# A change to a kernel

A Trainium2 kernel in raw Bass. Each change is traced through the code before it is run; then its result is given, and at the end why.

## The inputs

From the reference program:

~~~python
kernel_name = 'mk_xattn_seq_d2_seqx_r4_93c8c7'
~~~

The reference program's inputs, by name, type and shape:

~~~text
x: float32 [4, 512, 320]
ctx_768: float32 [4, 1601, 192]
L0_xattn_n1_g: float32 [320]
L0_xattn_n1_b: float32 [320]
L0_xattn_q1: float32 [320, 320]
L0_xattn_k1: float32 [320, 320]
L0_xattn_v1: float32 [320, 320]
L0_xattn_o1_w: float32 [320, 320]
L0_xattn_o1_b: float32 [320]
L0_xattn_n2_g: float32 [320]
L0_xattn_n2_b: float32 [320]
L0_xattn_q2: float32 [320, 320]
L0_xattn_k2: float32 [192, 320]
L0_xattn_v2: float32 [192, 320]
L0_xattn_o2_w: float32 [320, 320]
L0_xattn_o2_b: float32 [320]
L0_xattn_n3_g: float32 [320]
L0_xattn_n3_b: float32 [320]
L0_xattn_ff_w1: float32 [320, 2560]
L0_xattn_ff_b1: float32 [2560]
L0_xattn_ff_w2: float32 [1280, 320]
L0_xattn_ff_b2: float32 [320]
L1_xattn_n1_g: float32 [320]
L1_xattn_n1_b: float32 [320]
L1_xattn_q1: float32 [320, 320]
L1_xattn_k1: float32 [320, 320]
L1_xattn_v1: float32 [320, 320]
L1_xattn_o1_w: float32 [320, 320]
L1_xattn_o1_b: float32 [320]
L1_xattn_n2_g: float32 [320]
L1_xattn_n2_b: float32 [320]
L1_xattn_q2: float32 [320, 320]
L1_xattn_k2: float32 [192, 320]
L1_xattn_v2: float32 [192, 320]
L1_xattn_o2_w: float32 [320, 320]
L1_xattn_o2_b: float32 [320]
L1_xattn_n3_g: float32 [320]
L1_xattn_n3_b: float32 [320]
L1_xattn_ff_w1: float32 [320, 2560]
L1_xattn_ff_b1: float32 [2560]
L1_xattn_ff_w2: float32 [1280, 320]
L1_xattn_ff_b2: float32 [320]
~~~

## The kernel

This version passes the check below.

~~~python
from contextlib import ExitStack
import concourse.bass as bass
from concourse import mybir
F32 = mybir.dt.float32
F32R = mybir.dt.float32r
ALU = mybir.AluOpType
ACT = mybir.ActivationFunctionType
AX_X = mybir.AxisListType.X
P = 128
B, T, D = 4, 512, 320
L = 2
J, C = 1601, 192
H, DH = 20, 16
F = 4 * D
EPS = 1e-5
HG = 4
G = H // HG
TT = T // P
KC = 3
DC = [(c * P, min(P, D - c * P)) for c in range(KC)]
CC = C // 2
JP = J + 1
JT = (J + P - 1) // P
FM = F // P
N = L * B
STACK = {"q": (0, 1, 0), "k": (0, 0, 1)}
STACK_ROW = (0, DH, 3 * DH)
MAX_ROW = 2 * DH
ROWS = 4 * DH
SPLIT_RING = 3
VROW = H * (DH + 1)
CHUNKS = [(0, 402), (402, 400), (802, 400), (1202, 400)]
TC_CHUNKS = [(k, min(k + 4, JT)) for k in range(0, JT, 4)]
KEY_ROWS = {"S": [P] * TT, "C": [min(P, J - k * P) for k in range(JT)]}
UNITS = {"S": [(p, q, 0, 0, T) for p in range(HG // 2) for q in range(TT)],
         "C": [(p, q, c, n, cols) for p in range(HG // 2) for q in range(TT) for c, (n, cols) in enumerate(CHUNKS)]}
STAGE = {"n1": (0, 2), "n2": (0, 2), "n3": (0, 2), "gelu": (0, 1),
         "t1": (KC, 1), "t2": (KC, 1), "t3": (KC, 1), "q1": (KC, 3), "k1": (KC, 3), "q2": (KC, 3), "v1": (TT, 2),
         "o1": (TT, 3), "o2": (TT, 3), "tc": (2 * len(TC_CHUNKS), 1), "k2": (KC * len(CHUNKS), 2), "v2": (JT, 1),
         "g": (FM, 3), "a": (FM, 3), "ff2": (TT, 5)}
LN_STAGES = ("n1", "n2", "n3")
def quanta(stage):
    fills, each = STAGE[stage]
    return max(fills, 1) * each
def stages_beside(kind, i):
    if kind == "S":
        if i == 0:
            return [], [], [("n1", 1), ("t1", 1), ("q1", 1), ("k1", 1), ("tc", 0), ("k2", 0)]
        if i == 1:
            return [("v1", 1)], [("o1", 0), ("n2", 0), ("t2", 0), ("q2", 0), ("v2", 0)], []
        return [("v2", i - 1)], [(s, i - 2) for s in ("o2", "n3", "t3", "g", "gelu")], []
    if i == N - 1:
        return [("v2", i)], [(s, i - 1) for s in ("o2", "n3", "t3", "g", "gelu", "a", "ff2")], []
    now = [("a", i - 1), ("ff2", i - 1)] if i else []
    then = [("n1", i + 2)] if i + 2 < N else []
    then += [("o1", i + 1), ("tc", i + 1)]
    then += [("t1", i + 2)] if i + 2 < N else []
    then += [("n2", i + 1)]
    then += [(s, i + 2) for s in ("q1", "k1", "v1")] if i + 2 < N else []
    then += [(s, i + 1) for s in ("t2", "q2", "k2")]
    return ([], [], now + then) if i else ([], then, [])
PHASES = [("S", 0), ("S", 1)]
for _i in range(N - 2):
    PHASES += [("C", _i), ("S", _i + 2)]
PHASES += [("C", N - 2), ("C", N - 1)]
BEFORE = [(s, 0) for s in ("n1", "t1", "q1", "k1", "v1")]
BEHIND = [(s, N - 1) for s in ("o2", "n3", "t3", "g", "gelu", "a", "ff2")]
ORDER = BEFORE + [s for kind, i in PHASES for part in stages_beside(kind, i) for s in part] + BEHIND
assert len(set(ORDER)) == len(ORDER) and len(ORDER) == N * len(STAGE)
FILL0, LN0, SPLIT0 = {}, {}, {}
_fills = _splits = 0
for _s, _i in ORDER:
    FILL0[_s, _i] = _fills
    _fills += STAGE[_s][0]
    if _s in ("n1", "n2", "n3"):
        LN0[_s, _i] = len(LN0)
    if _s in ("q1", "k1", "q2", "k2"):
        SPLIT0[_s, _i] = _splits
        _splits += STAGE[_s][0]
def filled(stage, i):
    return FILL0[stage, i] + STAGE[stage][0]
USES = {"a": {"q1": "qkv1", "k1": "qkv1", "v1": "qkv1", "ff2": "ff_w2"}, "o": {"o1": 0, "o2": 1}, "q2": {"q2": 0},
        "kv2": {"k2": 0, "v2": 0}, "b1": {"n1": 0, "n3": 2}, "b2": {"n2": 1}}
LOAD_BEHIND, LOADED = {}, {}
for _w, _of in USES.items():
    _held = _user = None
    _count = 0
    for _s, _i in ORDER:
        if _s in _of:
            if (_of[_s], _i // B) != _held:
                _held, _count = (_of[_s], _i // B), _count + 1
                LOAD_BEHIND.setdefault(_user, []).append((_w, _of[_s], _i // B))
            LOADED[_w, _s, _i] = 16 * _count
            _user = (_s, _i)
class Group:
    def __init__(self, n, kind, i, g, step0, unit0):
        self.n, self.kind, self.i, self.g, self.par = n, kind, i, g, n % 2
        self.rows, self.units = KEY_ROWS[kind], UNITS[kind]
        self.kt, self.keys = len(self.rows), T if kind == "S" else JP
        self.step0, self.unit0 = step0, unit0
        self.end = step0 + self.kt
GROUPS = []
for _kind, _i in PHASES:
    for _g in range(G):
        _q = GROUPS[-1] if GROUPS else None
        GROUPS.append(Group(len(GROUPS), _kind, _i, _g, _q.end if _q else 0, _q.unit0 + len(_q.units) if _q else 0))
STEP = [(q, k) for q in GROUPS for k in range(q.kt)]
LAST_OF = {(q.kind, q.i): q for q in GROUPS}
def shares(total, parts):
    return [total * (k + 1) // parts - total * k // parts for k in range(parts)]
BEATS, QUANTA, UNITS_AT, TURN_AT = {}, {}, {}, {}
for _kind, _i in PHASES:
    _own = [q for q in GROUPS if (q.kind, q.i) == (_kind, _i)]
    _second, _behind, _any = (sum(quanta(s) for s, _ in part) for part in stages_beside(_kind, _i))
    _rest = _behind or _any
    _weights = [1] * G
    if _kind == "S":
        _weights = [2, 2, 2, 2, 6] if _i != 1 else [3, 3, 3, 1, 3]
    elif _i == N - 2:
        _weights = [1, 1, 1, 1, 0]
    _sum = 0
    for _q, _w in zip(_own, _weights):
        _next = GROUPS[_q.n + 1] if _q.n + 1 < len(GROUPS) else None
        _per = 8 if _kind == "S" and _next and _next.kind == "C" else 4
        _n = BEATS[_q.n] = _per * _q.kt
        _part = _rest * (_sum + _w) // sum(_weights) - _rest * _sum // sum(_weights)
        _sum += _w
        if _q.g == 0 and _behind:
            QUANTA[_q.n] = [0] * _per + shares(_second, _per) + [0] * _per + shares(_part, _n - 3 * _per)
        else:
            QUANTA[_q.n] = shares(_part, _n)
        if _next:
            _from, _to = (7, _n - 5) if _kind == "C" else (4, _n - 3)
            UNITS_AT[_q.n] = [0] * _from + shares(len(_next.units), _to - _from) + [0] * (_n - _to)
            TURN_AT[_q.n] = _n - 2
        else:
            UNITS_AT[_q.n], TURN_AT[_q.n] = [0] * _n, None
def blocks_kernel(nc, x, ctx_in, w, out):
    es = ExitStack()
    with es:
        def sb(name, shape, dt=F32):
            return es.enter_context(nc.sbuf_tensor(name, shape, dt))
        def sem(name):
            return es.enter_context(nc.semaphore(name))
        w_a = sb("w_a", [P, FM * D])
        w3 = w_a[:, 0:3 * KC * D].rearrange("p (i c n) -> p i c n", i=3, c=KC)
        wff2 = w_a[:, :].rearrange("p (m n) -> p m n", m=FM)
        wo = sb("wo", [P, G, D])
        w_q2 = sb("w_q2", [P, KC, D])
        w_kv2 = sb("w_kv2", [CC, 2, 2, D])
        brow = sb("brow", [P, 2, D])
        gcol = sb("gcol", [P, L, 3, 2, KC])
        b1col = sb("b1col", [P, L, 2, FM])
        wsq = {"q1": w3[:, 0], "k1": w3[:, 1], "v1": w3[:, 2], "q2": w_q2}
        X = sb("X", [P, B, TT, D])
        hT = sb("hT", [P, KC, T])
        stats = sb("stats", [P, TT, 6])
        mv = sb("mv", [P, 2, TT, 2])
        rstd = sb("rstd", [P, 2, 2, TT])
        cT_all = sb("cT", [P, 2, JP])
        cT, MXT = cT_all[0:CC], cT_all[CC:CC + 2 * HG, 0, 0:T]
        OA = {"S": sb("OA1", [P, G, T]), "C": sb("OA2", [P, G, T])}
        V = {"S": sb("V1", [P, TT * VROW + DH]), "C": sb("V2", [P, JT * VROW + DH])}
        KS = sb("KS", [P, 2, 2, JP], F32R)
        QS = sb("QS", [P, 2, 2, T], F32R)
        ET = sb("ET", [P, 2, HG, T])
        OU = sb("OU", [P, T])
        SH = sb("SH", [P, T])
        SUMS = sb("SUMS", [2 * 32, 2, 32])
        mx = sb("mx", [P, TT, HG, len(CHUNKS)])
        nm = sb("nm", [P, TT, HG])
        MS = sb("MS", [P, TT, 16], F32R)
        MS8 = MS[:, :, 0:2 * HG].rearrange("p t (h s) -> p t h s", s=2)
        uT = sb("uT", [P, FM * T])
        CT = uT[:, 0:JT * C].rearrange("p (k c) -> p k c", k=JT)
        WH = uT[:, 8 * T:10 * T].rearrange("p (a n) -> p a n", a=2)
        HN = uT[:, 5 * T:5 * T + TT * D].rearrange("p (t n) -> p t n", t=TT)
        wff1 = sb("wff1", [P, 2, KC, P])
        WS = sb("WS", [P, 2, 2, KC, P], F32R)
        HS = sb("HS", [P, 2, KC, T], F32R)
        HS_flat = HS[:, :, :, :].rearrange("p s c n -> p (s c) n")
        ident = sb("ident", [P, P])
        identr = sb("identr", [P, P], F32R)
        minus_half = sb("minus_half", [P, TT])
        pd = [es.enter_context(nc.psum_tensor(f"pd{i}", [P, 2, 512], F32)) for i in range(2)]
        pr = [es.enter_context(nc.psum_tensor(f"pr{i}", [P, 512], F32)) for i in range(2)]
        po = es.enter_context(nc.psum_tensor("po", [P, 512], F32))
        pf = es.enter_context(nc.psum_tensor("pf", [P, 512], F32))
        scr = {(k, i): nc.dram_tensor(f"scr_{k}_{i}", (H, ROWS, JP if k == "k2" else T), F32, kind="Internal").ap()
               for k in ("q1", "k1", "q2", "k2") for i in range(2)}
        inverses = nc.dram_tensor("inverses", (HG, T), F32, kind="Internal").ap()
        def high_tile(j, rows, cols):
            return HS_flat[0:rows, 2 * (j % SPLIT_RING), 0:cols]
        def low_tile(j, rows, cols):
            return HS_flat[0:rows, 2 * (j % SPLIT_RING) + 1, 0:cols]
        def whole_tile(j, rows, cols):
            return WH[0:rows, j % 2, 0:cols]
        def values(q, k, m, h):
            at = k * VROW + (q.g * HG + h) * (DH + 1)
            return V[q.kind][0:m, at:at + 32]
        zeroed = sem("zeroed")
        consts = sem("consts")
        identr_set = sem("identr_set")
        scratch_set = [sem(f"scratch_set{i}") for i in range(2)]
        x_in = sem("x_in")
        small_in = sem("small_in")
        w_in = {k: sem("w_in_" + k) for k in USES}
        ctx_in_sem = sem("ctx_loaded")
        wff1_in = [sem(f"wff1_in{i}") for i in range(2)]
        w_high = sem("w_high")
        w_low = sem("w_low")
        h_high = sem("h_high")
        h_low = sem("h_low")
        fill_ready = sem("fill_ready")
        fill_free = sem("fill_free")
        low_done = sem("low_done")
        stored = [sem(f"stored{i}") for i in range(SPLIT_RING)]
        stats_done = sem("stats_done")
        mean_done = sem("mean_done")
        var_done = sem("var_done")
        rstd_done = sem("rstd_done")
        norm_done = sem("norm_done")
        bias_done = sem("bias_done")
        gelu_done = sem("gelu_done")
        staged = [sem(f"staged{i}") for i in range(2)]
        unit_ready = sem("unit_ready")
        unit_free = sem("unit_free")
        max_steps = sem("max_steps")
        turned = sem("turned")
        max_copied = sem("max_copied")
        max_placed = sem("max_placed")
        score_ready = sem("score_ready")
        score_free = sem("score_free")
        weighed = sem("weighed")
        sums_out = sem("sums_out")
        sums_placed = sem("sums_placed")
        inverted = sem("inverted")
        inverse_stored = sem("inverse_stored")
        inverse_spread = sem("inverse_spread")
        divided = sem("divided")
        x_stored = sem("x_stored")
        block = es.enter_context(nc.Block())
        ZEROED = 3
        CONSTS = 6
        KEY_JOBS = [(c, n, cols) for n, cols in CHUNKS for c in range(KC)]
        ROW_JOBS = [(c, 0, T) for c in range(KC)]
        def jobs(stage):
            return KEY_JOBS if stage == "k2" else ROW_JOBS
        def chunk_no(stage, i, m):
            return i * 2 * FM + (0 if stage == "g" else FM) + m
        def chunk_fill(cc):
            i, c = divmod(cc, 2 * FM)
            return FILL0["g" if c < FM else "a", i] + c % FM
        def turn_of(q, beat):
            return GROUPS[q.n + 1] if beat == TURN_AT[q.n] else None
        def first_unit(q, beat):
            return sum(UNITS_AT[q.n][:beat])
        def behind(q, k, r, per, step, place):
            return GROUPS[q.n - 1] if q.n and k == step and r == {"middle": per // 2, "end": per - 1}[place] else None
        def weighed_at(q, k):
            s = q.step0 + k - 1
            return (s, *STEP[s]) if s >= 0 else None
        @block.sync
        def _(sp):
            def load_weights(which, what, l):
                if which == "a" and what == "qkv1":
                    sp.dma_start(w3, w["qkv1"][l]).then_inc(w_in["a"], 16)
                elif which == "a":
                    sp.dma_start(wff2, w["ff_w2"][l]).then_inc(w_in["a"], 16)
                elif which == "o":
                    sp.dma_start(wo[:, :, :], w["o"][l][:, what]).then_inc(w_in["o"], 16)
                elif which == "q2":
                    sp.dma_start(w_q2[:, :, :], w["q2"][l]).then_inc(w_in["q2"], 16)
                elif which == "kv2":
                    sp.dma_start(w_kv2[:, :, :, :], w["kv2"][l]).then_inc(w_in["kv2"], 16)
                else:
                    sp.dma_start(brow[:, what % 2, :], w["biases"][l:l + 1, what * D:(what + 1) * D].partition_broadcast(P)
                                 ).then_inc(w_in[which], 16)
            def load_context(i):
                full = (JT - 1) * P
                sp.dma_start(CT[:, 0:JT - 1, :], ctx_in[i % B, 0:full, :].rearrange("(t p) c -> p t c", p=P)
                             ).then_inc(ctx_in_sem, 16)
                sp.dma_start(CT[0:J - full, JT - 1, :], ctx_in[i % B, full:J, :]).then_inc(ctx_in_sem, 16)
            def load_chunk(cc):
                i, c = divmod(cc, 2 * FM)
                side, m = (1, c) if c < FM else (0, c - FM)
                if cc >= 2:
                    sp.wait_ge(w_low, cc - 1)
                sp.dma_start(wff1[:, cc % 2, :, :],
                             w["ff_w1"][i // B, m].rearrange("p (c v n) -> p c v n", c=KC, v=2)[:, :, side, :]
                             ).then_inc(wff1_in[cc % 2], 16)
            def store_split(stage, i, f):
                j, (c, n0, cols) = SPLIT0[stage, i] + f, jobs(stage)[f]
                r, m = DC[c]
                sp.wait_ge(low_done, j + 1)
                for s, part in enumerate(STACK[stage[0]]):
                    tile = (low_tile if part else high_tile)(j, m, cols).bitcast(F32)
                    sp.dma_start(scr[stage, i % 2][r // DH:(r + m) // DH, STACK_ROW[s]:STACK_ROW[s] + DH, n0:n0 + cols],
                                 tile).then_inc(stored[j % SPLIT_RING], 16)
            def beside():
                for stage, i in ORDER:
                    fills, each = STAGE[stage]
                    if stage == "n3":
                        for cc in (chunk_no("g", i, 0), chunk_no("g", i, 1)):
                            load_chunk(cc)
                    for f in range(max(fills, 1)):
                        for y in range(each):
                            if y == each - 1 and stage in ("q1", "k1", "q2", "k2"):
                                store_split(stage, i, f)
                            if y == each - 1 and stage in ("g", "a") and chunk_no(stage, i, f) + 2 < (i + 1) * 2 * FM:
                                load_chunk(chunk_no(stage, i, f) + 2)
                            yield
                    for which, what, l in LOAD_BEHIND.get((stage, i), []):
                        if which[0] == "b":
                            sp.wait_ge(bias_done, TT * (LN0[stage, i] + 1))
                        else:
                            sp.wait_ge(fill_ready, filled(stage, i))
                        load_weights(which, what, l)
                    if stage == "tc" and i == 0:
                        sp.wait_ge(fill_ready, filled(stage, i))
                        load_context(1)
                    if stage == "ff2" and i + 2 < N:
                        sp.wait_ge(fill_ready, filled(stage, i))
                        load_context(i + 2)
                    if stage == "ff2" and i // B == L - 1:
                        sp.wait_ge(fill_free, filled(stage, i))
                        sp.dma_start(out[i % B].rearrange("(t p) d -> p t d", p=P), X[:, i % B, :, :]
                                     ).then_inc(x_stored, 16)
            def stage_group(q):
                if q.n >= 2:
                    sp.wait_ge(score_ready, HG * GROUPS[q.n - 2].end)
                if q.g == 0:
                    kinds = ("q1", "k1") if q.kind == "S" else ("q2", "k2")
                    through = max(SPLIT0[k, q.i] + STAGE[k][0] for k in kinds)
                    for s in range(SPLIT_RING):
                        sp.wait_ge(stored[s], 48 * ((through - s + SPLIT_RING - 1) // SPLIT_RING))
                qs, ks = (scr[k + ("1" if q.kind == "S" else "2"), q.i % 2] for k in "qk")
                heads = slice(q.g * HG, q.g * HG + HG)
                sp.dma_start(KS[:, q.par, :, 0:q.keys].bitcast(F32), ks[heads].rearrange("(b e) r n -> (e r) b n", e=2)
                             ).then_inc(staged[q.par], 16)
                sp.dma_start(QS[:, q.par, :, :].bitcast(F32), qs[heads].rearrange("(b e) r n -> (e r) b n", e=2)
                             ).then_inc(staged[q.par], 16)
            def place_maxima(q):
                sp.wait_ge(max_copied, q.n + 1)
                for h in range(HG):
                    row = 64 * (h % 2) + MAX_ROW
                    sp.dma_start(QS[row:row + 2, q.par, h // 2, :].bitcast(F32), MXT[2 * h:2 * h + 2, :]
                                 ).then_inc(max_placed, 16)
            def place_sums(q):
                sp.wait_ge(sums_out, q.n + 1)
                for h in range(HG):
                    row = 32 * h + DH
                    sp.dma_start(SUMS[DH * h:DH * h + DH, 0, :], OU[row:row + 1, :].rearrange("o (a n) -> o a n", a=DH)
                                 ).then_inc(sums_placed, 16)
            def store_inverses(q):
                sp.wait_ge(inverted, q.n + 1)
                sp.dma_start(inverses.rearrange("h (a n) -> (h a) n", n=32), SUMS[:, 1, :]).then_inc(inverse_stored, 16)
            def spread_inverses(q):
                sp.wait_ge(inverse_stored, 16 * (q.n + 1))
                for h in range(HG):
                    sp.dma_start(SH[32 * h:32 * h + DH, :], inverses[h:h + 1, :].partition_broadcast(DH)
                                 ).then_inc(inverse_spread, 16)
            for b in range(B):
                sp.dma_start(X[:, b, :, :], x[b].rearrange("(t p) d -> p t d", p=P)).then_inc(x_in, 16)
                if b == 0:
                    for which, what, l in LOAD_BEHIND[None]:
                        if which in ("a", "b1"):
                            load_weights(which, what, l)
                    for l in range(L):
                        sp.dma_start(gcol[:, l, :, :, :], w["gains"][l]).then_inc(small_in, 16)
                        sp.dma_start(b1col[:, l, :, :], w["ff_b1"][l]).then_inc(small_in, 16)
            sp.wait_ge(consts, CONSTS)
            sp.wait_ge(zeroed, ZEROED)
            for p in range(2):
                for k in ("q", "k"):
                    for which in ("1", "2"):
                        to = scr[k + which, p]
                        n = to.shape[2]
                        ones = ET[0:2, :, :, :].rearrange("p (o a) h n -> p o (a h n)", o=1)
                        zeros = ET[32:32 + DH, :, :, :].rearrange("p (o a) h n -> p o (a h n)", o=1)
                        for r, src, rows in ((MAX_ROW, zeros, DH),) if k == "q" else (
                                (MAX_ROW, ones, 2), (MAX_ROW + 2, zeros, DH - 2)):
                            sp.dma_start(to[:, r:r + rows, :].rearrange("h r n -> r h n"),
                                         src[0:rows, :, 0:n].to_broadcast([rows, H, n])).then_inc(scratch_set[p], 16)
            for which, what, l in LOAD_BEHIND[None]:
                if which not in ("a", "b1"):
                    load_weights(which, what, l)
            load_context(0)
            fill = beside()
            for s in BEFORE:
                for _ in range(quanta(s[0])):
                    next(fill)
            for p in range(2):
                sp.wait_ge(scratch_set[p], 16 * 6)
            stage_group(GROUPS[0])
            place_maxima(GROUPS[0])
            for q in GROUPS:
                if q.n + 1 < len(GROUPS):
                    stage_group(GROUPS[q.n + 1])
                for beat in range(BEATS[q.n]):
                    per = BEATS[q.n] // q.kt
                    k, r = divmod(beat, per)
                    for _ in range(QUANTA[q.n][beat]):
                        next(fill)
                    if behind(q, k, r, per, 0, "end"):
                        place_sums(GROUPS[q.n - 1])
                    if behind(q, k, r, per, 1, "end"):
                        store_inverses(GROUPS[q.n - 1])
                    if behind(q, k, r, per, 2, "middle"):
                        spread_inverses(GROUPS[q.n - 1])
                    if turn_of(q, beat):
                        place_maxima(turn_of(q, beat))
            place_sums(GROUPS[-1])
            store_inverses(GROUPS[-1])
            spread_inverses(GROUPS[-1])
            for _ in fill:
                pass
            sp.wait_ge(x_stored, 16 * B)
            for which, own in w_in.items():
                sp.wait_ge(own, max(n for (k, _, _), n in LOADED.items() if k == which))
            sp.wait_ge(small_in, 16 * 2 * L)
            sp.wait_ge(x_in, 16 * B)
        @block.gpsimd
        def _(pool):
            gp = nc.gpsimd
            gp.memset(ET[:, :, :, :], 0.0).then_inc(zeroed, 1)
            gp.memset(hT[:, :, :], 0.0).then_inc(zeroed, 1)
            gp.memset(MS[:, :, :].bitcast(F32), 0.0).then_inc(zeroed, 1)
            pool.wait_ge(zeroed, ZEROED)
            gp.memset(ET[0:2, :, :, :], 1.0).then_inc(consts, 1)
            gp.memset(minus_half[:, :], -0.5).then_inc(consts, 1)
            gp.memset(SH[:, :], 1.0).then_inc(consts, 1)
            gp.memset(ident[:, :], 0.0).then_inc(identr_set, 1)
            pool.wait_ge(identr_set, 1)
            gp.affine_select(out=ident[:, :], in_=ident[:, :], compare_op=ALU.not_equal, fill=1.0,
                             base=0, pattern=[[-1, P]], channel_multiplier=1).then_inc(consts, 1)
            gp.memset(V["S"][:, :], 1.0).then_inc(consts, 1)
            gp.memset(V["C"][:, :], 1.0).then_inc(consts, 1)
            def split_chunk(cc):
                pool.wait_ge(w_high, cc + 1)
                gp.tensor_tensor(WS[:, cc % 2, 1], wff1[:, cc % 2], WS[:, cc % 2, 0].bitcast(F32), ALU.subtract
                                 ).then_inc(w_low, 1)
            def normalise(stage, i):
                no, s, b = LN0[stage, i], int(stage[1]) - 1, i % B
                pool.wait_ge(mean_done, TT * (no + 1))
                gp.tensor_scalar(rstd[:, no % 2, 0, :], mv[:, no % 2, :, 1], EPS, None, ALU.add).then_inc(var_done, 1)
                pool.wait_ge(var_done, no + 1)
                gp.tensor_tensor(rstd[:, no % 2, 1, :], rstd[:, no % 2, 0, :], minus_half[:, :], ALU.pow
                                 ).then_inc(rstd_done, 1)
                pool.wait_ge(rstd_done, no + 1)
                if FILL0[stage, i]:
                    pool.wait_ge(fill_ready, FILL0[stage, i])
                for t in range(TT):
                    gp.tensor_scalar(HN[:, t, :], X[:, b, t, :], mv[:, no % 2, t, 0:1], rstd[:, no % 2, 1, t:t + 1],
                                     ALU.subtract, ALU.mult).then_inc(norm_done, 1)
                buffer = "b2" if stage == "n2" else "b1"
                pool.wait_ge(w_in[buffer], LOADED[buffer, stage, i])
                for t in range(TT):
                    pool.wait_ge(norm_done, TT * no + t + 1)
                    gp.tensor_tensor(X[:, b, t, :], X[:, b, t, :], brow[:, s % 2, :], ALU.add).then_inc(bias_done, 1)
            def beside():
                for stage, i in ORDER:
                    fills, each = STAGE[stage]
                    if stage in LN_STAGES:
                        normalise(stage, i)
                    if stage == "n3":
                        for m in range(2):
                            split_chunk(chunk_no("g", i, m))
                    for f in range(max(fills, 1)):
                        for y in range(each):
                            if y == each - 1 and stage in ("q1", "k1", "q2", "k2"):
                                j, (c, _, cols) = SPLIT0[stage, i] + f, jobs(stage)[f]
                                m = DC[c][1]
                                pool.wait_ge(fill_free, FILL0[stage, i] + f + 1)
                                gp.tensor_tensor(low_tile(j, m, cols), whole_tile(j, m, cols),
                                                 high_tile(j, m, cols).bitcast(F32), ALU.subtract).then_inc(low_done, 1)
                            if y == each - 1 and stage == "t3":
                                pool.wait_ge(h_high, KC * i + f + 1)
                                gp.tensor_tensor(HS[:, 1, f, :], hT[:, f, :], HS[:, 0, f, :].bitcast(F32), ALU.subtract
                                                 ).then_inc(h_low, 1)
                            if y == each - 1 and stage in ("g", "a") and chunk_no(stage, i, f) + 2 < (i + 1) * 2 * FM:
                                split_chunk(chunk_no(stage, i, f) + 2)
                            yield
            def divide(q):
                pool.wait_ge(inverse_spread, 16 * HG * (q.n + 1))
                if q.i:
                    pool.wait_ge(fill_ready, filled("o1" if q.kind == "S" else "o2", q.i - 1))
                gp.tensor_tensor(OA[q.kind][:, q.g, :], OU[:, :], SH[:, :], ALU.mult).then_inc(divided, 1)
            fill = beside()
            for s in BEFORE:
                for _ in range(quanta(s[0])):
                    next(fill)
            for q in GROUPS:
                for beat in range(BEATS[q.n]):
                    per = BEATS[q.n] // q.kt
                    k, r = divmod(beat, per)
                    for _ in range(QUANTA[q.n][beat]):
                        next(fill)
                    if behind(q, k, r, per, 2, "end"):
                        divide(GROUPS[q.n - 1])
            divide(GROUPS[-1])
            for _ in fill:
                pass
        @block.scalar
        def _(act):
            copy, activation = nc.scalar.copy, nc.scalar.activation
            act.wait_ge(small_in, 16 * 2 * L)
            def split_chunk(cc):
                act.wait_ge(wff1_in[cc % 2], 16 * (cc // 2 + 1))
                if cc >= 2:
                    act.wait_ge(fill_ready, chunk_fill(cc - 2) + 1)
                copy(WS[:, cc % 2, 0], wff1[:, cc % 2]).then_inc(w_high, 1)
            def take(stage, i, f):
                no, l = FILL0[stage, i] + f, i // B
                if stage in ("o1", "o2", "a", "ff2"):
                    if stage == "a" and chunk_no(stage, i, f) + 2 < (i + 1) * 2 * FM:
                        split_chunk(chunk_no(stage, i, f) + 2)
                    return
                act.wait_ge(fill_ready, no + 1)
                if stage in ("t1", "t2", "t3"):
                    s, m = int(stage[1]) - 1, DC[f][1]
                    activation(hT[0:m, f, :], pf[0:m, :], ACT.Identity, scale=gcol[0:m, l, s, 0, f:f + 1],
                               bias=gcol[0:m, l, s, 1, f:f + 1]).then_inc(fill_free, 1)
                    if stage == "t3":
                        if f == 0:
                            through = max(SPLIT0[k] + STAGE[k[0]][0] for k in SPLIT0 if FILL0[k] < no)
                            for r in range(SPLIT_RING):
                                act.wait_ge(stored[r], 48 * ((through - r + SPLIT_RING - 1) // SPLIT_RING))
                        act.wait_ge(fill_free, no + 1)
                        copy(HS[:, 0, f, :], hT[:, f, :]).then_inc(h_high, 1)
                elif stage in ("q1", "k1", "q2", "k2"):
                    j, (c, _, cols) = SPLIT0[stage, i] + f, jobs(stage)[f]
                    m, scale = DC[c][1], DH ** -0.5 if stage[0] == "q" else 1.0
                    if j >= SPLIT_RING:
                        act.wait_ge(stored[j % SPLIT_RING], 48 * (j // SPLIT_RING))
                    activation(high_tile(j, m, cols), pf[0:m, 0:cols], ACT.Copy, scale=scale)
                    if j >= 2:
                        act.wait_ge(low_done, j - 1)
                    activation(whole_tile(j, m, cols), pf[0:m, 0:cols], ACT.Copy, scale=scale).then_inc(fill_free, 1)
                elif stage in ("v1", "v2"):
                    kind = "S" if stage == "v1" else "C"
                    if f == 0 and i:
                        act.wait_ge(weighed, LAST_OF[kind, i - 1].end)
                    m = KEY_ROWS[kind][f]
                    copy(V[kind][0:m, f * VROW:(f + 1) * VROW].rearrange("p (h d) -> p h d", d=DH + 1)[:, :, 0:DH],
                         pf[0:m, 0:D].rearrange("p (h d) -> p h d", d=DH)).then_inc(fill_free, 1)
                elif stage == "tc":
                    c, (k0, k1) = f // len(TC_CHUNKS), TC_CHUNKS[f % len(TC_CHUNKS)]
                    n0, cols = k0 * P, min(J, k1 * P) - k0 * P
                    if k1 == JT:
                        copy(cT[:, c, J:JP], pf[0:CC, cols - 1:cols])
                    copy(cT[:, c, n0:n0 + cols], pf[0:CC, 0:cols]).then_inc(fill_free, 1)
                elif stage == "g":
                    activation(uT[:, f * T:(f + 1) * T], pf[:, :], ACT.Identity, bias=b1col[:, l, 1, f:f + 1]
                               ).then_inc(fill_free, 1)
                    split_chunk(chunk_no(stage, i, f) + 2)
            def beside():
                for stage, i in ORDER:
                    fills, each = STAGE[stage]
                    if stage == "n3":
                        for m in range(2):
                            split_chunk(chunk_no("g", i, m))
                    if stage == "gelu":
                        act.wait_ge(fill_free, filled("g", i))
                        for m in range(FM):
                            activation(uT[:, m * T:(m + 1) * T], uT[:, m * T:(m + 1) * T], ACT.Gelu).then_inc(gelu_done, 1)
                    for f in range(max(fills, 1)):
                        for y in range(each):
                            if fills and y == each - 1:
                                take(stage, i, f)
                            yield
            def exponentials(q, k, pair):
                s = q.step0 + k
                if pair == 0 and s >= 2:
                    act.wait_ge(weighed, s - 1)
                for h in (2 * pair, 2 * pair + 1):
                    act.wait_ge(score_ready, HG * s + h + 1)
                    activation(ET[0:q.rows[k], s % 2, h, :], pr[h % 2][0:q.rows[k], :], ACT.Exp).then_inc(score_free, 1)
            def take_sums(q):
                act.wait_ge(weighed, q.end)
                if q.n:
                    act.wait_ge(divided, q.n)
                copy(OU[:, :], po[:, :]).then_inc(sums_out, 1)
            def take_maxima(q):
                act.wait_ge(turned, q.n + 1)
                if q.n:
                    act.wait_ge(max_placed, 16 * HG * q.n)
                copy(MXT, pd[0][0:2 * HG, 0, :]).then_inc(max_copied, 1)
            fill = beside()
            for s in BEFORE:
                for _ in range(quanta(s[0])):
                    next(fill)
            take_maxima(GROUPS[0])
            for p in range(2):
                act.wait_ge(scratch_set[p], 16 * 6)
            for q in GROUPS:
                for beat in range(BEATS[q.n]):
                    per = BEATS[q.n] // q.kt
                    k, r = divmod(beat, per)
                    for _ in range(QUANTA[q.n][beat]):
                        next(fill)
                    if r == 0:
                        exponentials(q, k, 0)
                    if r == per // 2:
                        exponentials(q, k, 1)
                    if behind(q, k, r, per, 0, "end"):
                        take_sums(GROUPS[q.n - 1])
                    if turn_of(q, beat):
                        take_maxima(turn_of(q, beat))
            take_sums(GROUPS[-1])
            for _ in fill:
                pass
        @block.vector
        def _(dve):
            v = nc.vector
            dve.wait_ge(consts, CONSTS)
            v.tensor_copy(identr[:, :], ident[:, :]).then_inc(identr_set, 1)
            def measure(stage, i):
                no, b = LN0[stage, i], i % B
                if stage == "n1":
                    if i < B:
                        dve.wait_ge(x_in, 16 * B)
                    else:
                        dve.wait_ge(fill_free, filled("ff2", i - B))
                else:
                    dve.wait_ge(fill_free, filled("o1" if stage == "n2" else "o2", i))
                for t in range(TT):
                    v.bn_stats(stats[:, t, :], X[:, b, t, :]).then_inc(stats_done, 1)
                if no >= 2:
                    dve.wait_ge(norm_done, TT * (no - 1))
                for t in range(TT):
                    dve.wait_ge(stats_done, TT * no + t + 1)
                    v.bn_aggr(mv[:, no % 2, t, :], stats[:, t, :]).then_inc(mean_done, 1)
            def take(stage, i, f):
                no, l, b = FILL0[stage, i] + f, i // B, i % B
                if stage in ("o1", "o2", "ff2"):
                    s = {"o1": "n1", "o2": "n2", "ff2": "n3"}[stage]
                    dve.wait_ge(bias_done, TT * LN0[s, i] + f + 1)
                    dve.wait_ge(fill_ready, no + 1)
                    v.tensor_tensor(X[:, b, f, :], pf[:, 0:D], X[:, b, f, :], ALU.add).then_inc(fill_free, 1)
                elif stage == "a":
                    dve.wait_ge(gelu_done, FM * i + f + 1)
                    dve.wait_ge(fill_ready, no + 1)
                    gate = uT[:, f * T:(f + 1) * T]
                    v.scalar_tensor_tensor(gate, pf[:, :], b1col[:, l, 0, f:f + 1], gate, ALU.add, ALU.mult
                                           ).then_inc(fill_free, 1)
            def beside():
                for stage, i in ORDER:
                    fills, each = STAGE[stage]
                    if stage in LN_STAGES:
                        measure(stage, i)
                    for f in range(max(fills, 1)):
                        for y in range(each):
                            if fills and y == each - 1:
                                take(stage, i, f)
                            yield
            def reduce(q, u):
                p, t, c, _, cols = q.units[u]
                no = q.unit0 + u
                dve.wait_ge(unit_ready, no + 1)
                v.reduce_max(mx[:, t, 2 * p:2 * p + 2, c], pd[no % 2][:, :, 0:cols], AX_X).then_inc(unit_free, 1)
                if u == len(q.units) - 1:
                    minus_maxima(q)
            def invert(q):
                dve.wait_ge(sums_placed, 16 * HG * (q.n + 1))
                v.reciprocal(SUMS[:, 1, :], SUMS[:, 0, :]).then_inc(inverted, 1)
            def minus_maxima(q):
                dve.wait_ge(unit_free, q.unit0 + len(q.units))
                v.tensor_reduce(nm[:, :, :], mx[:, :, :, 0:1 if q.kind == "S" else len(CHUNKS)], AX_X, ALU.max, negate=True
                                ).then_inc(max_steps, 1)
                if q.n:
                    dve.wait_ge(turned, q.n)
                dve.wait_ge(max_steps, 3 * q.n + 1)
                v.tensor_copy(MS8[:, :, :, 0], nm[:, :, :]).then_inc(max_steps, 1)
                dve.wait_ge(max_steps, 3 * q.n + 2)
                v.tensor_tensor(MS8[:, :, :, 1], nm[:, :, :], MS8[:, :, :, 0].bitcast(F32), ALU.subtract
                                ).then_inc(max_steps, 1)
            fill = beside()
            for s in BEFORE:
                for _ in range(quanta(s[0])):
                    next(fill)
            for u in range(len(GROUPS[0].units)):
                reduce(GROUPS[0], u)
            for q in GROUPS:
                for beat in range(BEATS[q.n]):
                    for _ in range(QUANTA[q.n][beat]):
                        next(fill)
                    for u in range(UNITS_AT[q.n][beat]):
                        reduce(GROUPS[q.n + 1], first_unit(q, beat) + u)
                    per = BEATS[q.n] // q.kt
                    k, r = divmod(beat, per)
                    if behind(q, k, r, per, 1, "middle"):
                        invert(GROUPS[q.n - 1])
            invert(GROUPS[-1])
            for _ in fill:
                pass
        @block.tensor
        def _(pe):
            mm = nc.tensor.matmul
            pe.wait_ge(zeroed, ZEROED)
            pe.wait_ge(consts, CONSTS)
            pe.wait_ge(identr_set, 2)
            def bank(no):
                if no:
                    pe.wait_ge(fill_free, no)
            def turn_norm(stage, i):
                for c, (r, m) in enumerate(DC):
                    bank(FILL0[stage, i] + c)
                    for t in range(TT):
                        if c == 0:
                            pe.wait_ge(norm_done, TT * LN0["n" + stage[1], i] + t + 1)
                        ins = nc.tensor.transpose(pf[0:m, t * P:(t + 1) * P], HN[:, t, r:r + m], ident[:, :])
                    ins.then_inc(fill_ready, 1)
                    yield
            def project(stage, i):
                buffer = "q2" if stage == "q2" else "a"
                pe.wait_ge(w_in[buffer], LOADED[buffer, stage, i])
                for c, (r, m) in enumerate(DC):
                    bank(FILL0[stage, i] + c)
                    for k in range(KC):
                        ins = mm(pf[0:m, :], wsq[stage][:, k, r:r + m], hT[:, k, :], start=k == 0, stop=k == KC - 1)
                        if k == KC - 1:
                            ins.then_inc(fill_ready, 1)
                        yield
            def self_values(i):
                pe.wait_ge(w_in["a"], LOADED["a", "v1", i])
                for t in range(TT):
                    bank(FILL0["v1", i] + t)
                    for k in range(KC):
                        ins = mm(pf[:, 0:D], hT[:, k, t * P:(t + 1) * P], w3[:, 2, k, :], start=k == 0, stop=k == KC - 1)
                        if k == 1:
                            yield
                    ins.then_inc(fill_ready, 1)
                    yield
            def turn_context(i):
                pe.wait_ge(ctx_in_sem, 32 * (i + 1))
                for f in range(2 * len(TC_CHUNKS)):
                    c, (k0, k1) = f // len(TC_CHUNKS), TC_CHUNKS[f % len(TC_CHUNKS)]
                    bank(FILL0["tc", i] + f)
                    for k in range(k0, k1):
                        m = KEY_ROWS["C"][k]
                        ins = nc.tensor.transpose(pf[0:CC, (k - k0) * P:(k - k0) * P + m],
                                                  CT[0:m, k, c * CC:(c + 1) * CC], ident[0:m, 0:m])
                    ins.then_inc(fill_ready, 1)
                    yield
            def cross_keys(i):
                pe.wait_ge(w_in["kv2"], LOADED["kv2", "k2", i])
                for f, (c, n0, cols) in enumerate(KEY_JOBS):
                    r, m = DC[c]
                    bank(FILL0["k2", i] + f)
                    for k in range(2):
                        ins = mm(pf[0:m, 0:cols], w_kv2[:, 0, k, r:r + m], cT[:, k, n0:n0 + cols], start=k == 0, stop=k == 1)
                        if k == 1:
                            ins.then_inc(fill_ready, 1)
                        yield
            def cross_values(i):
                pe.wait_ge(w_in["kv2"], LOADED["kv2", "v2", i])
                for j, m in enumerate(KEY_ROWS["C"]):
                    bank(FILL0["v2", i] + j)
                    for k in range(2):
                        ins = mm(pf[0:m, 0:D], cT[:, k, j * P:j * P + m], w_kv2[:, 1, k, :], start=k == 0, stop=k == 1)
                    ins.then_inc(fill_ready, 1)
                    yield
            def project_out(stage, i):
                kind = "S" if stage == "o1" else "C"
                pe.wait_ge(w_in["o"], LOADED["o", stage, i])
                pe.wait_ge(divided, LAST_OF[kind, i].n + 1)
                for t in range(TT):
                    bank(FILL0[stage, i] + t)
                    for g in range(G):
                        ins = mm(pf[:, 0:D], OA[kind][:, g, t * P:(t + 1) * P], wo[:, g, :], start=g == 0, stop=g == G - 1)
                        if g in (1, 3):
                            yield
                    ins.then_inc(fill_ready, 1)
                    yield
            def feed_forward(stage, i):
                pe.wait_ge(h_low, KC * (i + 1))
                for m in range(FM):
                    cc = chunk_no(stage, i, m)
                    pe.wait_ge(w_low, cc + 1)
                    bank(FILL0[stage, i] + m)
                    for k in range(KC):
                        for of_w, of_h in ((0, 0), (1, 0), (0, 1)):
                            ins = mm(pf[:, :], WS[:, cc % 2, of_w, k, :], HS[:, of_h, k, :], start=(k, of_w, of_h) == (0, 0, 0),
                                     stop=(k, of_h) == (KC - 1, 1))
                        if k == KC - 1:
                            ins.then_inc(fill_ready, 1)
                        yield
            def feed_back(i):
                pe.wait_ge(w_in["a"], LOADED["a", "ff2", i])
                for t in range(TT):
                    bank(FILL0["ff2", i] + t)
                    for m in range(FM):
                        ins = mm(pf[:, 0:D], uT[:, m * T + t * P:m * T + (t + 1) * P], wff2[:, m, :],
                                 start=m == 0, stop=m == FM - 1)
                        if m == FM - 1:
                            ins.then_inc(fill_ready, 1)
                        if m % 2:
                            yield
            def beside():
                for stage, i in ORDER:
                    if stage in ("t1", "t2", "t3"):
                        yield from turn_norm(stage, i)
                    elif stage in ("q1", "k1", "q2"):
                        yield from project(stage, i)
                    elif stage == "v1":
                        yield from self_values(i)
                    elif stage == "tc":
                        yield from turn_context(i)
                    elif stage == "k2":
                        yield from cross_keys(i)
                    elif stage == "v2":
                        yield from cross_values(i)
                    elif stage in ("o1", "o2"):
                        yield from project_out(stage, i)
                    elif stage in ("g", "a"):
                        yield from feed_forward(stage, i)
                    elif stage == "ff2":
                        yield from feed_back(i)
                    else:
                        for _ in range(quanta(stage)):
                            yield
            def unit(q, u):
                p, t, _, n0, cols = q.units[u]
                no = q.unit0 + u
                if u == 0:
                    pe.wait_ge(staged[q.par], 32 * (q.n // 2 + 1))
                if u == 0 and q.n:
                    pe.wait_ge(max_copied, q.n)
                if no >= 2:
                    pe.wait_ge(unit_free, no - 1)
                for e in range(2):
                    rows = slice(64 * e, 64 * e + ROWS)
                    ins = mm(pd[no % 2][:, e, 0:cols], QS[rows, q.par, p, t * P:(t + 1) * P],
                             KS[rows, q.par, p, n0:n0 + cols], start=True, stop=True)
                ins.then_inc(unit_ready, 1)
            def turn_maxima(q):
                pe.wait_ge(max_steps, 3 * (q.n + 1))
                for t in range(TT):
                    ins = mm(pd[0][0:16, 0, t * P:(t + 1) * P], MS[:, t, :], identr[:, :], start=True, stop=True)
                ins.then_inc(turned, 1)
            def scores(q, k, pair):
                s, m = q.step0 + k, q.rows[k]
                if k == 0 and pair == 0:
                    pe.wait_ge(max_placed, 16 * HG * (q.n + 1))
                for h in (2 * pair, 2 * pair + 1):
                    rows = slice(64 * (h % 2), 64 * (h % 2) + ROWS)
                    no = HG * s + h
                    if no >= 2:
                        pe.wait_ge(score_free, no - 1)
                    mm(pr[h % 2][0:m, :], KS[rows, q.par, pair, k * P:k * P + m], QS[rows, q.par, pair, :],
                       start=True, stop=True).then_inc(score_ready, 1)
            def weigh(s, q, k):
                m = q.rows[k]
                if k == 0:
                    if q.n:
                        pe.wait_ge(sums_out, q.n)
                    if q.g == 0:
                        pe.wait_ge(fill_free, filled("v1" if q.kind == "S" else "v2", q.i))
                pe.wait_ge(score_free, HG * (s + 1))
                for h in range(HG):
                    ins = mm(po[32 * h:32 * h + 32, :], values(q, k, m, h), ET[0:m, s % 2, h, :],
                             start=k == 0, stop=k == q.kt - 1)
                ins.then_inc(weighed, 1)
            fill = beside()
            for s in BEFORE:
                for _ in range(quanta(s[0])):
                    next(fill)
            for u in range(len(GROUPS[0].units)):
                unit(GROUPS[0], u)
            turn_maxima(GROUPS[0])
            for q in GROUPS:
                for beat in range(BEATS[q.n]):
                    per = BEATS[q.n] // q.kt
                    k, r = divmod(beat, per)
                    for _ in range(QUANTA[q.n][beat]):
                        next(fill)
                    for u in range(UNITS_AT[q.n][beat]):
                        unit(GROUPS[q.n + 1], first_unit(q, beat) + u)
                    if r == 0:
                        scores(q, k, 0)
                    if r == per // 2:
                        scores(q, k, 1)
                    if r == per - 1 and weighed_at(q, k):
                        weigh(*weighed_at(q, k))
                    if turn_of(q, beat):
                        turn_maxima(turn_of(q, beat))
            weigh(len(STEP) - 1, *STEP[-1])
            for _ in fill:
                pass
def kernel(**inputs):
    import numpy as np
    import concourse.bacc as bacc
    from concourse.bass_utils import run_bass_kernel_spmd as run
    def both(name):
        return np.stack([np.asarray(inputs[f"L{i}_xattn_{name}"]) for i in range(L)])
    def on_partitions(a):
        padded = np.zeros((L, KC * P, a.shape[2]), a.dtype)
        padded[:, :D] = a
        return padded.reshape(L, KC, P, -1).transpose(0, 2, 1, 3)
    def rows_of_heads(a):
        padded = np.zeros((L, G, HG, 32, D), a.dtype)
        padded[:, :, :, :DH] = a.reshape(L, G, HG, DH, D)
        return padded.reshape(L, G, P, D).transpose(0, 2, 1, 3)
    gains = np.stack([both(f"n{i + 1}_{k}") for i in range(3) for k in "gb"], axis=2)
    arrays = {
        "gains": on_partitions(gains).transpose(0, 1, 3, 2).reshape(L, P, 3, 2, KC),
        "qkv1": np.stack([on_partitions(both(k)) for k in ("q1", "k1", "v1")], axis=2),
        "q2": on_partitions(both("q2")),
        "biases": np.concatenate([both(k) for k in ("o1_b", "o2_b", "ff_b2")], axis=1),
        "o": np.stack([rows_of_heads(both(k + "_w")) for k in ("o1", "o2")], axis=2),
        "kv2": np.stack([both(k).reshape(L, 2, CC, D).transpose(0, 2, 1, 3) for k in ("k2", "v2")], axis=2),
        "ff_w1": on_partitions(both("ff_w1")).reshape(L, P, KC, 2, FM, P).transpose(0, 4, 1, 2, 3, 5).reshape(
            L, FM, P, KC * 2 * P),
        "ff_b1": both("ff_b1").reshape(L, 2, FM, P).transpose(0, 3, 1, 2),
        "ff_w2": both("ff_w2").reshape(L, FM, P, D).transpose(0, 2, 1, 3),
    }
    names = list(arrays)
    arrays.update(x=inputs["x"], ctx=inputs["ctx_768"])
    arrays = {f"{name}_dram": np.ascontiguousarray(a) for name, a in arrays.items()}
    nc = bacc.Bacc("TRN2", target_bir_lowering=False, num_devices=1)
    aps = {name: nc.dram_tensor(name, a.shape, mybir.dt.from_np(a.dtype), kind="ExternalInput").ap()
           for name, a in arrays.items()}
    out = nc.dram_tensor("out_dram", (B, T, D), F32, kind="ExternalOutput").ap()
    blocks_kernel(nc, aps["x_dram"], aps["ctx_dram"], {name: aps[f"{name}_dram"] for name in names}, out)
    return run(nc, [arrays], core_ids=[0]).results[0]["out_dram"]
~~~

## The check

Each version is built for the chip and then run in the instruction-level simulator with its race detector on. The run must end, and the outputs must be finite and agree with the reference within bounds. A version can fail by a data race, a semaphore race, a deadlock, NaN or inf, wrong values, a read of memory that it has not written, or a refusal by the build. The simulator fills memory that was never written with NaN and refuses most reads of bytes that still belong to an earlier tile. The race detector takes semaphore waits and drains, with what follows from them, as order. Queue order serves between TensorE's matmuls and transposes, except in the row-tile case below; on another engine it does not order a compute instruction's write after an earlier compute instruction's read, whatever the distance. It also counts as data races, when nothing orders them, two engines on one PSUM bank and 32-partition quadrant, reads included; two matmuls from different row tiles of one tiling mode into one bank and quadrant; and two Pool instructions in which different Q7 cores both read or both write the same 16 partitions, the cores being counted from each operand's start partition. A wait on an engine's compute instruction covers its earlier compute instructions. Most reads of SBUF or PSUM bytes last written under another tensor's name are refused, padding included.

## Change 1, to the kernel above

~~~diff
--- before.py
+++ after.py
@@ -126,7 +126,8 @@
         _part = _rest * (_sum + _w) // sum(_weights) - _rest * _sum // sum(_weights)
         _sum += _w
         if _q.g == 0 and _behind:
-            QUANTA[_q.n] = [0] * _per + shares(_second, _per) + [0] * _per + shares(_part, _n - 3 * _per)
+            _half = _per // 2 + 1
+            QUANTA[_q.n] = [0] * _half + shares(_second, _per) + [0] * _per + shares(_part, _n - 2 * _per - _half)
         else:
             QUANTA[_q.n] = shares(_part, _n)
         if _next:
@@ -881,7 +882,7 @@
                         scores(q, k, 0)
                     if r == per // 2:
                         scores(q, k, 1)
-                    if r == per - 1 and weighed_at(q, k):
+                    if r == per // 2 and weighed_at(q, k):
                         weigh(*weighed_at(q, k))
                     if turn_of(q, beat):
                         turn_maxima(turn_of(q, beat))
~~~

### Trace

1. Hunk one: for groups with `_q.g == 0 and _behind`, `QUANTA` gets `_half = _per // 2 + 1` leading zeros instead of `_per`, and the tail is spread over `_n - 2 * _per - _half` beats. It moves v1/v2 fills (pf, V) and the stages behind them (o1/o2, reading OA). Hunk two: `weigh` (po, ET, V, `weighed`) moves from `r == per - 1` to `r == per // 2`, after `scores(q, k, 1)`.

2. Lengths. A g=0 group is always followed by another group of its own kind, so `_per` is 4 and `_half` is 3. The list is 3 + 4 + 4 + (n − 11) = n. S has n = 16, C has n = 52. Every group's quanta total is unchanged, so group boundaries and ORDER are as before. Second fills now sit in beats 3..6; the tail starts at beat 11. Affected groups: S with i ≥ 1, C0 and C(N−1).

3. Does `weigh` find its V filled? The group's own step 0 is weighed at k=1, r=2, beat 6, and waits `fill_free, filled("v1" ...)`. For S1, v1 has 8 quanta: 2,2,2,2 over beats 3..6. For C(N−1), v2 has 13: 3,3,3,4. In the PE loop `next(fill)` runs before `weigh` in beat 6, and `self_values` and `cross_values` both increment before their last yield. All fills are therefore issued ahead of the wait. ACT takes the last one at beat 6 before `exponentials(q, k, 1)`. No cycle.

4. Can V be overwritten while the previous group is still weighed? The previous group's last step is weighed at beat 2. ACT's first take is at beat 3 and holds on `act.wait_ge(weighed, LAST_OF[kind, i - 1].end)`. PE has issued that weigh at beat 2, before the fill. The order rests on the semaphore, and the producer comes earlier in the queue. With the old placement (r=3, after the quanta) two fills in beat 3 would have stalled on `bank`; the second hunk removes that.

5. Does `weigh` at r=2 close a loop with ACT? It waits `score_free, HG * (s + 1)` for step s = current − 1, whose second pair was issued on ACT in the previous step. The current pair 1 scores wait only on this step's or earlier exponentials. ACT's pair 0 waits `weighed, s - 1`, namely step s−2, now weighed earlier. ET's two slots keep that guard. At S0, beat 2, `weighed_at` returns None for s = −1.

6. po turnover: the last weigh at beat 2 raises `weighed` to q.end; `take_sums` runs on ACT at beat 3 after two v1 (or three v2) takes, whose PE work is in beat 3 too. It also waits `divided, q.n`, from a divide issued by Pool in the previous group. PE's next start in po is at beat 6, behind `pe.wait_ge(sums_out, q.n)`. The chain advances without PE being blocked first, and ACT and PE never share po unordered.

7. Do stages behind start before the divide they need? Divide of the previous group is issued on Pool at k=2, `"end"`, beat 11, after that beat's quanta. The tail also starts at beat 11. For S with i ≥ 2, `_behind` is 12+2+3+30+1 = 48, g0's share is 48·2//14 = 6, and `shares(6, 5)[0]` = 1. For S1, 39·3//13 = 9 and `shares(9, 5)[0]` = 1. For C0, 17 over 41 gives 0; for C(N−1), 19 over 41 gives 0.

8. So PE stops in beat 11 on `pe.wait_ge(divided, LAST_OF[kind, i].n + 1)`. Is divide reachable then? Pool's first o1/o2 quantum contains no instruction; n2/n3 `normalise` comes 12 quanta later. DVE's invert is at beat 6, SP's `store_inverses` at beat 7 and `spread_inverses` at beat 10, all before SP's beat 11 fill. SP's load behind v2 at beat 11 waits `fill_ready` from beat 6 PE work. Divide's own wait is on an earlier i's o1/o2. It closes.

9. Turn beat: n−2 has r=2 for per 4, so weigh precedes `turn_maxima`; banks po and pd[0] differ, and weigh waits only on earlier exponentials. For per 8, weigh is at r=4 and turn at r=6. Scores' two row tiles keep separate banks pr[0], pr[1]; po takes only full-height weigh matmuls starting at row 0.

10. Shared buffers uT, hT, cT and HS are ordered by `fill_ready`, `fill_free` and `stored` counts derived from unchanged ORDER. OA's write waits `fill_ready` of the previous o1/o2, and its read waits `divided`. Earlier beats remove none of these waits.

11. Forecast: pass. The riskiest access is the o1/o2 read of OA issued in the divide's own beat; `pe.wait_ge(divided, ...)` orders it, and Pool's empty first quantum lets divide issue.

Verdict before the run: it passes the check (chance of passing: 93 in 100).

### Result

The version passed the check. It also gave the right result on a Trainium2 chip.

## Why change 1 passed

A near version deadlocked:

~~~text
DeadlockException: Deadlock detected!
simulate(): machine quiescent with 15 timeline(s) still parked — deadlock:
  Core 0: ACT waits for PE, PE waits for ACT.
  Core 0: ACT is stuck at I-4632 (TensorCopy, kernel.py:545): fill_ready (Sem120) is 45 and must be >= 46. PE I-18514 (Matmult, kernel.py:730) would add 1, but comes 7 instructions after I-18506, where PE is stuck; 650 more instructions wou
~~~

From that version to this one:

~~~diff
--- before.py
+++ after.py
@@ -127,5 +127,6 @@
         _sum += _w
         if _q.g == 0 and _behind:
-            QUANTA[_q.n] = [0] * _per + shares(_second, _per) + [0] * _per + shares(_part, _n - 3 * _per)
+            _half = _per // 2 + 1
+            QUANTA[_q.n] = [0] * _half + shares(_second, _per) + [0] * _per + shares(_part, _n - 2 * _per - _half)
         else:
             QUANTA[_q.n] = shares(_part, _n)
~~~

The delicate place is the first weighing of S1's first group, the only one there that waits on the v1 fills (`if q.g == 0`). With `if r == per // 2 and weighed_at(q, k):` it falls on beat 6, and there `weigh` waits `fill_free, filled("v1" ...)`. PE must therefore already have issued all four v1 fills.

`_half = _per // 2 + 1` secures this: 4 // 2 + 1 = 3 zeros, then 8 quanta over beats 3 to 6, two per beat. `next(fill)` runs before `weigh` in beat 6, so the last fill is ahead of the wait.

The near version kept `[0] * _per`, so the quanta fell on beats 4 to 7 and the fourth fill came on beat 7, behind the wait. The message fits: counted along ORDER, 13 fills (BEFORE), 9 for t1, q1, k1 of i = 1, 8 for tc and 12 for k2 make 42, so v1 of i = 1 fills 43 to 46. ACT lacks exactly 46, and PE I-18514, which would add it, comes after I-18506, where PE is stuck. The message does not name the wait there, but the code leaves only one. ACT, at beat 7, is past the exponentials of beat 6, so PE has issued that beat's scores, and between them and the missing fill only `weigh`'s `fill_free` wait is unmet.

The rule comes from the code: a queue issues in order, so a wait must not precede, on its own queue, the work that meets it. Starting no earlier than beat 3 also matters, since beat 2 still weighs the previous group, whose V the fills overwrite.

The trace in hindsight. Step 3 decided it, by placing the last v1 fill in beat 6 ahead of `weigh`; the near run's deadlock shows that same ordering broken.

Step 6, "after two v1 (or three v2) takes": v1 takes two quanta per fill and beat 3 has two quanta, so one v1 take. Step 4, "two fills in beat 3 would have stalled": beat 3 holds one v1 fill, which would not wait on another, or three v2 fills. Step 9, "only full-height weigh matmuls": the last C tile has 1601 − 12·128 = 65 rows. None changes the outcome.

The pass settles the doubt of steps 7 and 8: the tail starting in the divide's own beat 11 causes no deadlock. The chip run also gave the right result.

To carry over. When a consumer with a semaphore wait moves earlier in a beat schedule, recount the beat of the last producer on the same engine's queue, and check too that the producers, if moved up, still follow the last use of what they overwrite.
